# Attention block: initialisation of the augmented K rows moved to another engine, query-buffer release reordered between engines, and scratch DRAM tensors re-dimensioned by batch, across the three phases

A Trainium2 kernel in raw Bass, reviewed for correctness before it was run.

## The reference

~~~python
import numpy as np
import jax
import jax.numpy as jnp
def _softmax(x, axis=-1):
    return jax.nn.softmax(x, axis=axis)
def _gelu(x):
    return jax.nn.gelu(x, approximate=True)
def _silu(x):
    return jax.nn.silu(x)
def _sigmoid(x):
    return jax.nn.sigmoid(x)
def _layernorm(x, axis=-1, eps=1e-05):
    m = jnp.mean(x, axis=axis, keepdims=True)
    v = jnp.var(x, axis=axis, keepdims=True)
    return (x - m) / jnp.sqrt(v + eps)
def _scatter_add(tgt, idx, src, axis=0):
    return tgt.at[idx].add(src)
def _segment_sum(src, seg, n):
    return jax.ops.segment_sum(src, seg, n)
kernel_name = 'mk_cond_resid_d1_seqx_r2_ea1cd0'
def setup_inputs(seed: int=0):
    np.random.seed(seed)
    _w = jnp.asarray
    def _rec_inputs():
        import jax
        import jax.numpy as jnp
        _rk = jax.random.key(seed)
        x = 7.22e-05 + 1 * jax.random.normal(jax.random.fold_in(_rk, 1), (2, 2048, 512), jnp.float32)
        _lenS = 2048 - jax.random.randint(jax.random.fold_in(_rk, 7), (2,), 0, max(1, 2048 // 4) + 1, jnp.int32)
        _lenS2 = 2048 - jax.random.randint(jax.random.fold_in(_rk, 8), (2,), 0, max(1, 2048 // 4) + 1, jnp.int32)
        cond_256 = 0.000887014 + 1.03683 * jax.random.normal(jax.random.fold_in(_rk, 11), (2, 128), jnp.float32)
        return (x, cond_256)
    x, cond_256 = _rec_inputs()
    def _L0_cond_setup():
        import jax, jax.numpy as jnp
        import numpy as np
        D_MODEL = 512
        D_T = 128
        N_HEADS = 16
        HIDDEN = 4 * D_MODEL
        EPS = 1e-06
        def _tc_rmsnorm(x, t, gw, gb, bw, bb):
            g = (t @ gw.T + gb)[:, None, :]
            b = (t @ bw.T + bb)[:, None, :]
            inv_rms = jax.lax.rsqrt(jnp.mean(x * x, axis=-1, keepdims=True) + EPS)
            return g * x * inv_rms + b
        def _attention(x, Wq, Wk, Wv, Wo):
            B, L, D = x.shape
            H = N_HEADS
            dh = D // H
            scale = np.sqrt(dh).astype(np.float32)
            q = (x @ Wq.T).reshape(B, L, H, dh)
            k = (x @ Wk.T).reshape(B, L, H, dh)
            v = (x @ Wv.T).reshape(B, L, H, dh)
            attn = jnp.einsum('blhd,bmhd->bhlm', q, k) / scale
            p = jax.nn.softmax(attn, axis=-1)
            o = jnp.einsum('bhlm,bmhd->blhd', p, v).reshape(B, L, D)
            return o @ Wo.T
        def _swiglu(x, gate_w, hid_w, out_w):
            return jax.nn.silu(x @ gate_w.T) * (x @ hid_w.T) @ out_w.T
        key = jax.random.key(seed)
        ks = jax.random.split(key, 20)
        B, L = (8, 512)
        s_d = 1.0 / np.sqrt(D_MODEL)
        s_t = 1.0 / np.sqrt(D_T)
        s_h = 1.0 / np.sqrt(HIDDEN)
        return {'x': jax.random.normal(ks[0], (B, L, D_MODEL), jnp.float32), 't': jax.random.normal(ks[1], (B, D_T), jnp.float32), 'Wq': jax.random.normal(ks[2], (D_MODEL, D_MODEL), jnp.float32) * s_d, 'Wk': jax.random.normal(ks[3], (D_MODEL, D_MODEL), jnp.float32) * s_d, 'Wv': jax.random.normal(ks[4], (D_MODEL, D_MODEL), jnp.float32) * s_d, 'Wo': jax.random.normal(ks[5], (D_MODEL, D_MODEL), jnp.float32) * s_d, 'g1w': jax.random.normal(ks[6], (D_MODEL, D_T), jnp.float32) * s_t, 'g1b': jnp.ones((D_MODEL,), jnp.float32), 'b1w': jax.random.normal(ks[7], (D_MODEL, D_T), jnp.float32) * s_t, 'b1b': jnp.zeros((D_MODEL,), jnp.float32), 'g2w': jax.random.normal(ks[8], (D_MODEL, D_T), jnp.float32) * s_t, 'g2b': jnp.ones((D_MODEL,), jnp.float32), 'b2w': jax.random.normal(ks[9], (D_MODEL, D_T), jnp.float32) * s_t, 'b2b': jnp.zeros((D_MODEL,), jnp.float32), 'gate_w': jax.random.normal(ks[10], (HIDDEN, D_MODEL), jnp.float32) * s_d, 'hid_w': jax.random.normal(ks[11], (HIDDEN, D_MODEL), jnp.float32) * s_d, 'out_w': jax.random.normal(ks[12], (D_MODEL, HIDDEN), jnp.float32) * s_h}
    _L0_cond_all = _L0_cond_setup()
    _L0_cond_in = {k: v for k, v in _L0_cond_all.items() if k in ('Wq', 'Wk', 'Wv', 'Wo', 'g1w', 'g1b', 'b1w', 'b1b', 'g2w', 'g2b', 'b2w', 'b2b', 'gate_w', 'hid_w', 'out_w')}
    del _L0_cond_all
    return {'x': x, 'cond_256': cond_256, 'L0_cond_Wq': _L0_cond_in['Wq'], 'L0_cond_Wk': _L0_cond_in['Wk'], 'L0_cond_Wv': _L0_cond_in['Wv'], 'L0_cond_Wo': _L0_cond_in['Wo'], 'L0_cond_g1w': _L0_cond_in['g1w'], 'L0_cond_g1b': _L0_cond_in['g1b'], 'L0_cond_b1w': _L0_cond_in['b1w'], 'L0_cond_b1b': _L0_cond_in['b1b'], 'L0_cond_g2w': _L0_cond_in['g2w'], 'L0_cond_g2b': _L0_cond_in['g2b'], 'L0_cond_b2w': _L0_cond_in['b2w'], 'L0_cond_b2b': _L0_cond_in['b2b'], 'L0_cond_gate_w': _L0_cond_in['gate_w'], 'L0_cond_hid_w': _L0_cond_in['hid_w'], 'L0_cond_out_w': _L0_cond_in['out_w']}
def reference(x, cond_256, L0_cond_Wq, L0_cond_Wk, L0_cond_Wv, L0_cond_Wo, L0_cond_g1w, L0_cond_g1b, L0_cond_b1w, L0_cond_b1b, L0_cond_g2w, L0_cond_g2b, L0_cond_b2w, L0_cond_b2b, L0_cond_gate_w, L0_cond_hid_w, L0_cond_out_w):
    import jax
    import jax.numpy as jnp
    def _L0_cond_ref(x, t, Wq, Wk, Wv, Wo, g1w, g1b, b1w, b1b, g2w, g2b, b2w, b2b, gate_w, hid_w, out_w):
        import jax, jax.numpy as jnp
        import numpy as np
        D_MODEL = 512
        D_T = 128
        N_HEADS = 16
        HIDDEN = 4 * D_MODEL
        EPS = 1e-06
        def _tc_rmsnorm(x, t, gw, gb, bw, bb):
            g = (t @ gw.T + gb)[:, None, :]
            b = (t @ bw.T + bb)[:, None, :]
            inv_rms = jax.lax.rsqrt(jnp.mean(x * x, axis=-1, keepdims=True) + EPS)
            return g * x * inv_rms + b
        def _attention(x, Wq, Wk, Wv, Wo):
            B, L, D = x.shape
            H = N_HEADS
            dh = D // H
            scale = np.sqrt(dh).astype(np.float32)
            q = (x @ Wq.T).reshape(B, L, H, dh)
            k = (x @ Wk.T).reshape(B, L, H, dh)
            v = (x @ Wv.T).reshape(B, L, H, dh)
            attn = jnp.einsum('blhd,bmhd->bhlm', q, k) / scale
            p = jax.nn.softmax(attn, axis=-1)
            o = jnp.einsum('bhlm,bmhd->blhd', p, v).reshape(B, L, D)
            return o @ Wo.T
        def _swiglu(x, gate_w, hid_w, out_w):
            return jax.nn.silu(x @ gate_w.T) * (x @ hid_w.T) @ out_w.T
        x = x + _attention(_tc_rmsnorm(x, t, g1w, g1b, b1w, b1b), Wq, Wk, Wv, Wo)
        return x + _swiglu(_tc_rmsnorm(x, t, g2w, g2b, b2w, b2b), gate_w, hid_w, out_w)
    x = x + _L0_cond_ref(x, cond_256, L0_cond_Wq, L0_cond_Wk, L0_cond_Wv, L0_cond_Wo, L0_cond_g1w, L0_cond_g1b, L0_cond_b1w, L0_cond_b1b, L0_cond_g2w, L0_cond_g2b, L0_cond_b2w, L0_cond_b2b, L0_cond_gate_w, L0_cond_hid_w, L0_cond_out_w)
    return x
_drawn_inputs = setup_inputs
def setup_inputs(seed=0):
    import zlib
    import numpy as np
    out = dict(_drawn_inputs(seed))
    spreads = {'L0_cond_g1b': (1.0, 0.2),
     'L0_cond_b1b': (0.0, 0.1),
     'L0_cond_g2b': (1.0, 0.2),
     'L0_cond_b2b': (0.0, 0.1)}
    factors = {}
    for name, (base, spread) in spreads.items():
        noise = np.random.default_rng([zlib.crc32(name.encode()), seed]).standard_normal(out[name].shape)
        drawn = base * np.exp(spread * noise) if base else spread * noise
        out[name] = jnp.asarray(drawn.astype(out[name].dtype))
    for name, factor in factors.items():
        out[name] = (out[name] * factor).astype(out[name].dtype)
    return out
~~~

## The kernel before

This version failed with a data race:

~~~text
RaceCondition: Serialization hazard (Pool instruction with Q7 core 0 writing SBUF partitions 96-111 then Pool instruction with Q7 core 6 writing SBUF partitions 96-111): the earlier instruction is Pool instruction #17 and engine Pool is only synchronized with Pool instructions through #16 when the current instruction issues; two Q7 cores both reading, or both writing, the same 16 SBUF partitions at the same time can corrupt data and hang the Pool engine (seen on trn2 hardware). Make the Pool engine wait for the earlier instruction's completion before it issues the current one.
Earlier instruction:
I-2075 :  PL Memset out=[dt.float32@p2_k_stat_set+786432:[[8192, 2], [1, 8192]]] mode=Const constant=1065353216  update:S[p2_aug_ones]++1
Current instruction:
I-2086 :  PL TensorCopy out=[dt.float32@p2_v_stat_set:[[2048, 128], [1, 128]]] in=[dt.float32@p2_v_next_set:[[4096, 128], [1, 128]]]  update:S[p2_v_copied]++1
~~~

Parts that the change does not touch are left out, as marked.

~~~python
from contextlib import ExitStack
import concourse.bass as bass
from concourse import mybir
F32 = mybir.dt.float32
F32R = mybir.dt.float32r
ALU = mybir.AluOpType
ACT = mybir.ActivationFunctionType
AX_X = mybir.AxisListType.X
P = 128
B, L, D, HEADS, HIDDEN = 2, 2048, 512, 16, 2048
DH = D // HEADS
TOKENS = B * L
CH = 512
CHUNKS = TOKENS // CH
CPB = L // CH
KT = D // P
HG = P // DH
GROUPS = HEADS // HG
EPS = 1e-6
SCALE = 1.0 / float(DH) ** 0.5
PASSES = ((0, 0), (0, 1), (1, 0))
NORM = 3 + KT
class Rig:
    def __init__(self, nc, ctx, tag):
        self.nc, self.ctx, self.tag = nc, ctx, tag
    def sb(self, name, shape, dt=F32):
        return self.ctx.enter_context(self.nc.sbuf_tensor(f"{self.tag}_{name}", shape, dt))
    def ps(self, name, shape, dt=F32):
        return self.ctx.enter_context(self.nc.psum_tensor(f"{self.tag}_{name}", shape, dt))
    def sem(self, name):
        return self.ctx.enter_context(self.nc.semaphore(f"{self.tag}_{name}"))
def project(nc, xT, cT, wT, modT, mod_bias, ones_in, qk_scr, v_scr, mod):
    QK = 2 * GROUPS
    TILES = QK + CH // P
    BANKS = 6
    SLOTS = 4
    VSLOTS = 2
    with ExitStack() as ctx:
# ... lines 39 to 51 left out
        out_qk = rig.sb("out_qk", [P, SLOTS, 2, CH])
        out_v = rig.sb("out_v", [P, VSLOTS, D])
        tile = rig.ps("tile", [P, BANKS, CH])
        ss = rig.ps("ss", [P, CH])
# ... lines 56 to 63 left out
        sq_ready = rig.sem("sq_ready")
        ss_ready = rig.sem("ss_ready")
        rms_ready = rig.sem("rms_ready")
        norm_step = rig.sem("norm_step")
        h_hi = rig.sem("h_hi")
        h_ready = rig.sem("h_ready")
        tile_ready = rig.sem("tile_ready")
        tile_hi = rig.sem("tile_hi")
        tile_free = rig.sem("tile_free")
        qk_stored = [rig.sem(f"qk_stored{i}") for i in range(SLOTS)]
        v_stored = [rig.sem(f"v_stored{i}") for i in range(VSLOTS)]
        with nc.Block() as block:
            @block.gpsimd
            def _(pool):
                def load_x(c, par):
                    pool.dma_start(xc[:, par, :, :], xT[:, c, :, :].rearrange("k p t -> p k t")
                                   ).then_inc(x_in[par], 16)
                load_x(0, 0)
                pool.dma_start(ones[:, :], ones_in[:, :]).then_inc(consts_in, 16)
                pool.dma_start(cond[:, :], cT[:, :]).then_inc(consts_in, 16)
                pool.dma_start(bias[:, :, :, :], mod_bias[:, :, :, :]).then_inc(consts_in, 16)
                pool.dma_start(mod_w[:, :, :], modT[:, :, :]).then_inc(consts_in, 16)
                load_x(1, 1)
                with pool.Fori(1, CHUNKS // 2) as it:
                    for par in range(2):
                        c = it * 2 + par
                        pool.wait_ge(h_ready, c - 1)
                        load_x(c, par)
            @block.sync
            def _(sp):
                for j in range(3):
                    sp.dma_start(w_raw[:, j, :, :], wT[j].rearrange("(k p) n -> p k n", p=P)
                                 ).then_inc(weights_in, 16)
                with sp.Fori(0, CHUNKS) as c:
                    for k in range(TILES):
                        sp.wait_ge(tile_free, c * TILES + BANKS + k + 1)
                        if k < QK:
                            for part in range(2):
                                sp.dma_start(qk_scr[k % 2, part, k // 2, c, :, :],
                                             out_qk[:, k % SLOTS, part, :]
                                             ).then_inc(qk_stored[k % SLOTS], 16)
                        else:
                            j = k - QK
                            sp.dma_start(v_scr[c, j, :, :], out_v[:, j % VSLOTS, :]
                                         ).then_inc(v_stored[j % VSLOTS], 16)
                for s in range(SLOTS):
                    sp.wait_ge(qk_stored[s], 32 * (QK // SLOTS) * CHUNKS)
                for s in range(VSLOTS):
                    sp.wait_ge(v_stored[s], 16 * (TILES - QK) // VSLOTS * CHUNKS)
            @block.scalar
            def _(act):
                def square(c, par, x_count):
                    act.wait_ge(x_in[par], x_count)
                    act.wait_ge(ss_ready, c)
                    act.activation(sq[:, :, :], xc[:, par, :, :], ACT.Square).then_inc(sq_ready, 1)
                def root(c):
                    act.wait_ge(ss_ready, c + 1)
                    act.activation(rms[:, :], ss[:, :], ACT.Sqrt, scale=1.0 / D, bias=EPS
                                   ).then_inc(rms_ready, 1)
                def norm_hi(c, par):
                    act.wait_ge(norm_step, (c + 1) * NORM)
                    act.activation(h[:, par, 0, :, :], xc[:, par, :, :], ACT.Copy
                                   ).then_inc(h_hi, 1)
                def chunk(c, par, x_count, norm_next):
                    if norm_next:
                        square(c + 1, 1 - par, x_count)
                    for k in range(QK):
                        act.wait_ge(tile_ready, c * TILES + k + 1)
                        act.wait_ge(qk_stored[k % SLOTS],
                                    c * (32 * (QK // SLOTS)) + 32 * (k // SLOTS))
                        act.activation(out_qk[:, k % SLOTS, 0, :].bitcast(F32R),
                                       tile[:, k % BANKS, :], ACT.Copy).then_inc(tile_hi, 1)
                        if norm_next and k == 3:
                            root(c + 1)
                    if norm_next:
                        norm_hi(c + 1, 1 - par)
                act.wait_ge(x_in[0], 16)
                act.activation(sq[:, :, :], xc[:, 0, :, :], ACT.Square).then_inc(sq_ready, 1)
                act.wait_ge(weights_in, 48)
                for j in range(3):
                    act.activation(w_part[:, 0, j, :, :], w_raw[:, j, :, :], ACT.Copy
                                   ).then_inc(weight_hi, 1)
                root(0)
                norm_hi(0, 0)
                with act.Fori(0, CHUNKS // 2 - 1) as it:
                    chunk(it * 2, 0, it * 16 + 16, True)
                    chunk(it * 2 + 1, 1, it * 16 + 32, True)
                chunk(CHUNKS - 2, 0, 16 * (CHUNKS // 2), True)
                chunk(CHUNKS - 1, 1, None, False)
            @block.vector
            def _(dve):
# ... lines 155 to 176 left out
                def chunk(c, par, norm_next):
# ... lines 178 to 186 left out
                    for k in range(QK, TILES):
                        j = k - QK
                        dve.wait_ge(tile_ready, c * TILES + k + 1)
                        dve.wait_ge(v_stored[j % VSLOTS],
                                    c * (16 * (TILES - QK) // VSLOTS) + 16 * (j // VSLOTS))
                        dve.tensor_copy(out_v[:, j % VSLOTS, :], tile[:, k % BANKS, :]
                                        ).then_inc(tile_free, 1)
                dve.wait_ge(mod_sums, 1)
# ... lines 195 to 203 left out
                norm_lo(0, 0)
                with dve.Fori(0, CHUNKS // 2 - 1) as it:
                    chunk(it * 2, 0, True)
                    chunk(it * 2 + 1, 1, True)
                chunk(CHUNKS - 2, 0, True)
                chunk(CHUNKS - 1, 1, False)
            @block.tensor
            def _(pe):
# ... lines 212 to 246 left out
                pe.wait_ge(weights_split, 3)
                with pe.Fori(0, CHUNKS // 2 - 1) as it:
                    chunk(it * 2, 0, True)
                    chunk(it * 2 + 1, 1, True)
                chunk(CHUNKS - 2, 0, True)
                chunk(CHUNKS - 1, 1, False)
def attend(nc, qk_scr, v_scr, o_scr, ones_in, ident_in):
    STAGES = B * GROUPS * CPB
    MT = L // P
    QT = CH // P
    KC = L // CH
    ROWS = 3 * DH
    AUG = ROWS + 2
    MAXMM = HG * QT * KC
    SLOT = MAXMM + 2
    UNITS = 8
    UPS = 2 * MT
    KV_DMAS = 3 * HG + 1
    with ExitStack() as ctx:
        rig = Rig(nc, ctx, "p2")
        q_stat = rig.sb("q_stat", [ROWS, HG, CH], F32R)
        q_mov = rig.sb("q_mov", [AUG, 2, HG, CH], F32R)
        k_mov = rig.sb("k_mov", [ROWS, 2, HG, L], F32R)
        k_stat = rig.sb("k_stat", [AUG, HG, L], F32R)
        v_next = rig.sb("v_next", [P, 2, MT, P])
        v_stat = rig.sb("v_stat", [P, MT, P])
        prob = rig.sb("prob", [P, UNITS, 2, CH])
        part = rig.sb("part", [P, HG * QT, KC])
        negmax = rig.sb("negmax", [P, HG * QT])
        negmax_part = rig.sb("negmax_part", [P, 2, HG * QT])
        rows = rig.sb("rows", [HG * QT, 2, P])
        recip = rig.sb("recip", [P, CH])
        o_sb = rig.sb("o_sb", [P, CH])
        ones = rig.sb("ones", [P, DH])
        ident = rig.sb("ident", [P, P])
        sT = rig.ps("sT", [P, 2, 2, CH])
        smax = rig.ps("smax", [P, 2, CH])
        o_ps = rig.ps("o_ps", [P, CH])
        den = rig.ps("den", [P, CH])
        consts_in = rig.sem("consts_in")
        aug_ones = rig.sem("aug_ones")
        kv_in = rig.sem("kv_in")
        q_in = [rig.sem(f"q_in{h}") for h in range(HG)]
        q_copied = rig.sem("q_copied")
        k_copied = rig.sem("k_copied")
        v_copied = rig.sem("v_copied")
        smax_ready = rig.sem("smax_ready")
        smax_free = rig.sem("smax_free")
        negmax_step = rig.sem("negmax_step")
        rows_in = rig.sem("rows_in")
        sT_ready = rig.sem("sT_ready")
        exp_done = rig.sem("exp_done")
        pv_done = rig.sem("pv_done")
        recip_ready = rig.sem("recip_ready")
        o_ready = rig.sem("o_ready")
        o_stored = rig.sem("o_stored")
        PV0 = UNITS // 2
        with nc.Block() as block:
            @block.sync
            def _(sp):
                def load_kv(bg):
                    g, c0 = bg % GROUPS, bg // GROUPS * CPB
                    for r, src in enumerate((0, 0, 1)):
                        for h in range(HG):
                            sp.dma_start(
                                k_mov[r * DH:(r + 1) * DH, bg % 2, h, :].bitcast(F32)
                                .rearrange("p (c t) -> p c t", c=CPB),
                                qk_scr[1, src, g, bass.ds(c0, CPB), h * DH:(h + 1) * DH, :]
                                .rearrange("c p t -> p c t")).then_inc(kv_in, 16)
                    for_v = v_scr[bass.ds(c0, CPB), :, :, bass.ds(g * P, P)]
                    sp.dma_start(v_next[:, bg % 2, :, :].rearrange("p (c j) d -> p c j d", c=CPB),
                                 for_v.rearrange("c j p d -> p c j d")).then_inc(kv_in, 16)
                def load_q(bg, ch, h):
                    g, c = bg % GROUPS, bg // GROUPS * CPB + ch
                    for r, src in enumerate((0, 1, 0)):
                        sp.dma_start(q_stat[r * DH:(r + 1) * DH, h, :].bitcast(F32),
                                     qk_scr[0, src, g, c, h * DH:(h + 1) * DH, :]
                                     ).then_inc(q_in[h], 16)
                def group(bg, last):
                    for ch in range(CPB):
                        s = bg * CPB + ch
                        if ch == 0 and not last:
                            copies = sp.snap(s * MT)
                            sp.wait_ge(kv_in, bg * (16 * KV_DMAS) + 16 * KV_DMAS)
                            sp.wait_ge(v_copied, copies)
                            load_kv(bg + 1)
                        for h in range(HG):
                            if last and ch == CPB - 1:
                                break
                            used = sp.snap(s * SLOT + (h + 1) * QT * KC)
                            copied = sp.snap(s * HG + h + 1)
                            sp.wait_ge(smax_ready, used)
                            sp.wait_ge(q_copied, copied)
                            if ch < CPB - 1:
                                load_q(bg, ch + 1, h)
                            else:
                                load_q(bg + 1, 0, h)
                        sp.wait_ge(smax_free, s * SLOT + 2 + SLOT)
                        for r in range(2):
                            sp.dma_start(
                                q_mov[ROWS + r:ROWS + r + 1, s % 2, :, :].bitcast(F32)
                                .rearrange("o h (q t) -> o (h q) t", q=QT),
                                rows[:, r, :]).then_inc(rows_in, 16)
                load_kv(0)
                for h in range(HG):
                    load_q(0, 0, h)
                sp.dma_start(ones[:, :], ones_in[:, 0:DH]).then_inc(consts_in, 16)
                sp.dma_start(ident[:, :], ident_in[:, :]).then_inc(consts_in, 16)
                with sp.Fori(0, B * GROUPS - 1) as bg:
                    group(bg, False)
                group(B * GROUPS - 1, True)
            @block.gpsimd
            def _(pool):
                def copies(s, first):
                    for h in range(HG):
                        pool.wait_ge(q_in[h], s * 48 + 48)
                        if not first:
                            pool.wait_ge(sT_ready, s * UPS - UPS)
                        pool.tensor_copy(q_mov[0:ROWS, s % 2, h, :],
                                         q_stat[:, h, :].bitcast(F32)).then_inc(q_copied, 1)
                    pool.wait_ge(kv_in, s // CPB * (16 * KV_DMAS) + 16 * KV_DMAS)
                    par = s // CPB % 2
                    for i in range(MT):
                        if not first:
                            pool.wait_ge(sT_ready, s * UPS - UPS + 2 * i + 2)
                        pool.tensor_copy(k_stat[0:ROWS, :, i * P:(i + 1) * P],
                                         k_mov[:, par, :, i * P:(i + 1) * P].bitcast(F32)
                                         ).then_inc(k_copied, 1)
                        if not first:
                            pool.wait_ge(pv_done, s * MT - MT + PV0 + i + 1)
                        pool.tensor_copy(v_stat[:, i, :], v_next[:, par, i, :]
                                         ).then_inc(v_copied, 1)
                def store_o(bg, ch):
                    pool.dma_start(o_scr[bg % GROUPS, bg // GROUPS * CPB + ch, :, :], o_sb[:, :]
                                   ).then_inc(o_stored, 16)
                pool.memset(k_stat[ROWS:AUG, :, :].bitcast(F32), 1.0).then_inc(aug_ones, 1)
                copies(0, True)
                with pool.Fori(1, STAGES) as s:
                    copies(s, False)
                    pool.wait_ge(o_ready, s)
                    store_o((s - 1) // CPB, (s - 1) % CPB)
                pool.wait_ge(o_ready, STAGES)
                store_o(B * GROUPS - 1, CPB - 1)
                pool.wait_ge(o_stored, 16 * STAGES)
            @block.scalar
            def _(act):
                act.sem_inc(exp_done, 2)
                with act.Fori(0, STAGES) as s:
                    for n in range(UPS):
                        act.wait_ge(sT_ready, s * UPS + n + 1)
                        act.wait_ge(pv_done, s * MT + n // 2 + 1)
                        act.activation(prob[:, n % UNITS, :, :], sT[:, n % 2, :, :], ACT.Exp,
                                       scale=SCALE).then_inc(exp_done, 1)
            @block.vector
            def _(dve):
                dve.sem_inc(smax_free, 2)
                def maxima(s):
                    for k in range(MAXMM):
                        dve.wait_ge(smax_ready, s * SLOT + k + 1)
                        dve.tensor_reduce(part[:, k // KC, k % KC:k % KC + 1], smax[:, k % 2, :],
                                          AX_X, ALU.max).then_inc(smax_free, 1)
                    dve.wait_ge(smax_free, s * SLOT + 2 + MAXMM)
                    dve.tensor_reduce(negmax[:, :], part[:, :, :], AX_X, ALU.max, negate=True
                                      ).then_inc(negmax_step, 1)
                    dve.wait_ge(negmax_step, s * 3 + 1)
                    dve.tensor_copy(negmax_part[:, 0, :].bitcast(F32R), negmax[:, :]
                                    ).then_inc(negmax_step, 1)
                    dve.wait_ge(negmax_step, s * 3 + 2)
                    dve.tensor_tensor(negmax_part[:, 1, :], negmax[:, :],
                                      negmax_part[:, 0, :], ALU.subtract).then_inc(negmax_step, 1)
                    dve.wait_ge(rows_in, s * 32)
                    for r in range(2):
                        dve.wait_ge(smax_ready, s * SLOT + MAXMM + r + 1)
                        dve.tensor_copy(rows[:, r, :], smax[0:HG * QT, r, 0:P]
                                        ).then_inc(smax_free, 1)
                def output(s):
                    dve.wait_ge(pv_done, s * MT + PV0 + MT)
                    dve.reciprocal(recip[:, :], den[:, :]).then_inc(recip_ready, 1)
                    dve.wait_ge(recip_ready, s + 1)
                    dve.wait_ge(o_stored, s * 16)
                    dve.tensor_tensor(o_sb[:, :], o_ps[:, :], recip[:, :], ALU.mult
                                      ).then_inc(o_ready, 1)
                maxima(0)
                with dve.Fori(1, STAGES) as s:
                    maxima(s)
                    output(s - 1)
                output(STAGES - 1)
            @block.tensor
            def _(pe):
                MAX_STEPS = 14
                def scores_T(s, i, pair):
                    n = 2 * i + pair
                    pe.wait_ge(exp_done, s * UPS + n + 1)
                    for j in range(2):
                        h = 2 * pair + j
                        mm = pe.matmul(sT[:, n % 2, j, :], k_stat[:, h, i * P:(i + 1) * P],
                                       q_mov[:, s % 2, h, :], start=True, stop=True)
                    mm.then_inc(sT_ready, 1)
                def scores_for_max(s, k):
                    h, q, kc = k // (QT * KC), k // KC % QT, k % KC
                    if k % (QT * KC) == 0:
                        pe.wait_ge(q_in[h], s * 48 + 48)
                    pe.wait_ge(smax_free, s * SLOT + k + 1)
                    pe.matmul(smax[:, k % 2, :], q_stat[:, h, q * P:(q + 1) * P],
                              k_mov[:, s // CPB % 2, h, kc * CH:(kc + 1) * CH],
                              start=True, stop=True).then_inc(smax_ready, 1)
                def transpose_max(s):
                    pe.wait_ge(negmax_step, s * 3 + 3)
                    for r in range(2):
                        pe.wait_ge(smax_free, s * SLOT + MAXMM + r + 1)
                        pe.transpose(smax[0:HG * QT, r, 0:P], negmax_part[:, r, :], ident[:, :]
                                     ).then_inc(smax_ready, 1)
                def times_v(s, i):
                    pe.wait_ge(exp_done, s * UPS + 2 + 2 * i + 2)
                    pe.wait_ge(v_copied, s * MT + i + 1)
                    if i == 0:
                        pe.wait_ge(o_ready, s)
                    for lhs, out in ((v_stat, o_ps), (None, den)):
                        for h in range(HG):
                            cols = slice(h * DH, (h + 1) * DH)
                            stat = ones[:, :] if lhs is None else lhs[:, i, cols]
                            mm = pe.matmul(out[cols, :], stat,
                                           prob[:, (2 * i + h // 2) % UNITS, h % 2, :],
                                           start=(i == 0), stop=(i == MT - 1))
                    mm.then_inc(pv_done, 1)
                def stage(s, with_max, with_softmax):
                    if with_max:
                        pe.wait_ge(kv_in, s // CPB * (16 * KV_DMAS) + 16 * KV_DMAS)
                    if with_softmax:
                        pe.wait_ge(rows_in, s * 32)
                        pe.wait_ge(q_copied, s * HG)
                    for i in range(MT):
                        ks = list(range(MAXMM * i // MAX_STEPS,
                                        min(MAXMM * (i + 1) // MAX_STEPS, MAXMM)))
                        for pair in range(2):
                            if with_softmax:
                                if pair == 0:
                                    pe.wait_ge(k_copied, s * MT - MT + i + 1)
                                scores_T(s - 1, i, pair)
                            if with_max:
                                half = (len(ks) + 1) // 2
# ... lines 488 to 493 left out
                    if with_softmax:
                        times_v(s - 1, MT - 1)
                pe.sem_inc(pv_done, PV0)
                pe.wait_ge(consts_in, 32)
                pe.wait_ge(aug_ones, 1)
                stage(0, True, False)
                with pe.Fori(1, STAGES) as s:
                    stage(s, True, True)
                stage(STAGES, False, True)
def feed(nc, xT, woT, w_blocks, ones_in, o_scr, out, mod):
    HB = 2 * P
    NB = HIDDEN // HB
    HT = HB // P
    WIDTH = 2 * KT * HB + HT * D
    TPB = CPB * HT
    ITER = 2 * TPB
    with ExitStack() as ctx:
# ... lines 511 to 515 left out
        w_part = rig.sb("w_part", [P, 2, 2, WIDTH], F32R)
        o_raw = rig.sb("o_raw", [P, KT, CH])
        x1 = rig.sb("x1", [P, KT, CH])
        rms = rig.sb("rms", [P, CH])
# ... lines 520 to 526 left out
        wo_raw = w_raw[:, 0:KT * D].rearrange("p (k n) -> p k n", k=KT)
        def gate_up(parity, part, which, kt, ht):
            at = (which * KT + kt) * HB + ht * P
            return w_part[:, parity, part, at:at + P]
        def down(parity, part, ht, f):
            at = 2 * KT * HB + ht * D + f * P
            return w_part[:, parity, part, at:at + P]
        consts_in = rig.sem("consts_in")
        wo_hi = rig.sem("wo_hi")
        wo_split = rig.sem("wo_split")
        x_in = [rig.sem(f"x_in{c}") for c in range(CPB)]
        o_in = rig.sem("o_in")
        o_hi = rig.sem("o_hi")
        o_split = rig.sem("o_split")
        proj_ready = rig.sem("proj_ready")
        x1_ready = rig.sem("x1_ready")
        y_init = rig.sem("y_init")
        sq_ready = rig.sem("sq_ready")
        ss_ready = rig.sem("ss_ready")
        rms_ready = rig.sem("rms_ready")
        norm_step = rig.sem("norm_step")
        h_hi = rig.sem("h_hi")
        h_ready = rig.sem("h_ready")
        w_in = rig.sem("w_in")
        w_hi = rig.sem("w_hi")
        w_split = rig.sem("w_split")
        gu_ready = rig.sem("gu_ready")
        silu_done = rig.sem("silu_done")
        gu_free = rig.sem("gu_free")
        a_hi = rig.sem("a_hi")
        a_ready = rig.sem("a_ready")
        down_done = rig.sem("down_done")
        y_added = rig.sem("y_added")
        y_stored = rig.sem("y_stored")
        with nc.Block() as block:
            @block.sync
            def _(sp):
                def load_o(b, ch):
                    sp.dma_start(o_raw[:, :, :], o_scr[:, b * CPB + ch, :, :]
                                 .rearrange("g p t -> p g t")).then_inc(o_in, 16)
                sp.dma_start(ones[:, :], ones_in[:, :]).then_inc(consts_in, 16)
                sp.dma_start(wo_raw, woT.rearrange("(k p) n -> p k n", p=P)
                             ).then_inc(consts_in, 16)
                with sp.Fori(0, B) as b:
                    sp.wait_ge(y_stored, b * (16 * CPB))
                    for ch in range(CPB):
                        sp.wait_ge(o_split, b * CPB + ch)
                        load_o(b, ch)
                        sp.dma_start(y[:, ch, :, :], xT[:, b * CPB + ch, :, :]
                                     .rearrange("k p t -> p k t")).then_inc(x_in[ch], 16)
                    with sp.Fori(0, NB) as j:
                        sp.wait_ge(ss_ready, b * CPB + CPB)
                        sp.wait_ge(w_split, b * NB + j)
                        sp.dma_start(w_raw[:, :], w_blocks[j, :, :]).then_inc(w_in, 16)
                    sp.wait_ge(y_added, b * (NB * CPB) + NB * CPB)
                    for ch in range(CPB):
                        sp.dma_start(out[:, b * CPB + ch, :, :].rearrange("k p t -> p k t"),
                                     y[:, ch, :, :]).then_inc(y_stored, 16)
                sp.wait_ge(y_stored, B * CPB * 16)
            @block.gpsimd
            def _(pool):
                with pool.Fori(0, B * NB) as w:
                    pool.wait_ge(w_in, w * 16 + 16)
                    pool.wait_ge(down_done, w * TPB)
                    pool.tensor_copy(w_part[:, w % 2, 0, :], w_raw[:, :]).then_inc(w_hi, 1)
                    pool.wait_ge(w_hi, w + 1)
                    pool.tensor_tensor(w_part[:, w % 2, 1, :], w_raw[:, :],
                                       w_part[:, w % 2, 0, :].bitcast(F32), ALU.subtract
                                       ).then_inc(w_split, 1)
            @block.scalar
            def _(act):
                def o_hi_part(b, ch):
                    act.wait_ge(o_in, (b * CPB + ch) * 16 + 16)
                    act.activation(h[:, 0, ch, :, :], o_raw[:, :, :], ACT.Copy).then_inc(o_hi, 1)
                act.wait_ge(consts_in, 32)
                act.activation(wo_part[:, 0, :, :], wo_raw, ACT.Copy).then_inc(wo_hi, 1)
                act.wait_ge(wo_split, 1)
                with act.Fori(0, B) as b:
                    act.wait_ge(down_done, b * (NB * TPB) + TPB)
                    act.wait_ge(w_split, b * NB)
                    o_hi_part(b, 0)
                    for ch in range(CPB):
                        c = b * CPB + ch
                        if ch + 1 < CPB:
                            o_hi_part(b, ch + 1)
# ... lines 612 to 631 left out
            def _(dve):
                dve.sem_inc(gu_free, 2)
                dve.sem_inc(a_ready, 2)
                def o_lo_part(b, ch):
                    dve.wait_ge(o_hi, b * CPB + ch + 1)
                    dve.tensor_tensor(h[:, 1, ch, :, :], o_raw[:, :, :],
                                      h[:, 0, ch, :, :].bitcast(F32), ALU.subtract
                                      ).then_inc(o_split, 1)
                def add_y(done, t):
                    dve.wait_ge(down_done, done + TPB + t + 1)
# ... lines 642 to 697 left out
            def _(pe):
                pe.sem_inc(down_done, TPB)
                def project_o(b, ch):
                    c, at = b * CPB + ch, 4 * ((ch + 1) % 2)
                    pe.wait_ge(o_split, c + 1)
                    if ch == 0:
                        pe.wait_ge(y_added, b * (NB * CPB))
# ... lines 705 to 731 left out
                    mm.then_inc(gu_ready, 1)
                def down_tile(done, t, added):
                    parity, ht = t // TPB, t % HT
                    pe.wait_ge(a_ready, done + t + 3)
                    if ht == 0:
                        pe.wait_ge(y_added, added + t // HT)
                    for f in range(KT):
                        for n, (stat, mov) in enumerate(PASSES):
                            mm = pe.matmul(bank[:, 4 + f, :], down(parity, stat, ht, f),
                                           a[:, t % 2, mov, :], start=(ht == 0 and n == 0),
                                           stop=(ht == HT - 1 and n == 2))
                    mm.then_inc(down_done, 1)
                pe.wait_ge(consts_in, 32)
                pe.wait_ge(wo_split, 1)
                with pe.Fori(0, B) as b:
                    project_o(b, 0)
                    for ch in range(CPB):
                        c = b * CPB + ch
                        if ch + 1 < CPB:
                            project_o(b, ch + 1)
                        pe.wait_ge(sq_ready, c + 1)
                        pe.wait_ge(x1_ready, c + 1)
                        for k in range(KT):
                            mm = pe.matmul(bank[:, 4 * ((ch + 1) % 2), :], ones[:, :], sq[:, k, :],
                                           start=(k == 0), stop=(k == KT - 1))
                        mm.then_inc(ss_ready, 1)
                    with pe.Fori(0, NB // 2) as hp:
                        pe.wait_ge(h_ready, b * CPB + CPB)
                        done = (b * (NB // 2) + hp) * ITER
                        added = (b * (NB // 2) + hp) * (ITER // HT)
                        for t in range(ITER):
                            if t % TPB == 0:
                                pe.wait_ge(w_split, b * NB + hp * 2 + t // TPB + 1)
                            tile(done, t)
                            if t > 0:
                                down_tile(done, t - 1, added)
                        down_tile(done, ITER - 1, added)
def build(nc, xT, cT, wT, modT, mod_bias, woT, w_blocks, ones_in, ident_in, out):
    qk_scr = nc.dram_tensor("qk_scr", (2, 2, GROUPS, CHUNKS, P, CH), F32).ap()
    v_scr = nc.dram_tensor("v_scr", (CHUNKS, CH // P, P, D), F32).ap()
    o_scr = nc.dram_tensor("o_scr", (GROUPS, CHUNKS, P, CH), F32).ap()
    with nc.sbuf_tensor("mod", [P, B, 4, KT], F32) as mod:
        project(nc, xT, cT, wT, modT, mod_bias, ones_in, qk_scr, v_scr, mod)
        attend(nc, qk_scr, v_scr, o_scr, ones_in, ident_in)
        feed(nc, xT, woT, w_blocks, ones_in, o_scr, out, mod)
def kernel(**inputs):
    import numpy as np
    import concourse.bacc as bacc
    from concourse import mybir as mb
    from concourse.bass_utils import run_bass_kernel_spmd as run
    def w(name):
        return np.asarray(inputs["L0_cond_" + name])
    def features_first(v):
        return v.reshape(CHUNKS, CH, KT, P).transpose(2, 0, 3, 1)
    def vector(name):
        return w(name).reshape(KT, P).T
    blocks, hb = 8, 256
    gate = w("gate_w").T.reshape(KT, P, blocks, hb).transpose(2, 1, 0, 3)
    hid = w("hid_w").T.reshape(KT, P, blocks, hb).transpose(2, 1, 0, 3)
    down = w("out_w").T.reshape(blocks, hb // P, P, D).transpose(0, 2, 1, 3)
    bias = np.stack([vector(n) for n in ("g1b", "b1b", "g2b", "b2b")], axis=1)
    arrays = {
        "xT": features_first(np.asarray(inputs["x"])),
        "cT": np.asarray(inputs["cond_256"]).T,
        "wT": np.stack([w(n).T for n in ("Wq", "Wk", "Wv")]),
        "modT": np.stack([w(n).T for n in ("g1w", "b1w", "g2w", "b2w")], axis=1),
        "mod_bias": np.stack([bias, bias], axis=1),
        "woT": w("Wo").T,
        "w_blocks": np.concatenate([v.reshape(blocks, P, -1) for v in (gate, hid, down)], axis=2),
        "ones": np.ones((P, P), np.float32),
        "ident": np.eye(P, dtype=np.float32),
    }
    nc = bacc.Bacc("TRN2", target_bir_lowering=False, num_devices=1)
    arrays = {f"in_{k}": np.ascontiguousarray(v) for k, v in arrays.items()}
    args = [nc.dram_tensor(k, v.shape, mb.dt.from_np(v.dtype), kind="ExternalInput").ap()
            for k, v in arrays.items()]
    out = nc.dram_tensor("out", (KT, CHUNKS, P, CH), F32, kind="ExternalOutput").ap()
    build(nc, *args, out)
    got = run(nc, [arrays], core_ids=[0]).results[0]["out"]
    return np.ascontiguousarray(got.transpose(1, 3, 0, 2)).reshape(B, L, D)
~~~

## The change

The change removes the hazard between Pool cores by letting VectorE write the two rows of ones in `k_stat`, so that every remaining Pool compute instruction starts at partition 0. It also lightens the SP queue. The scratch tensors gain an explicit batch dimension so that addresses need less arithmetic, the snapped registers go away, and the wait on `q_copied` moves from SP to TensorE, which passes the ordering on through `smax_ready`. A wait on `o_split` that other waits already imply is dropped for the first chunk of each batch.

~~~diff
--- before.py
+++ after.py
@@ -98,14 +98,14 @@
                     for k in range(TILES):
                         sp.wait_ge(tile_free, c * TILES + BANKS + k + 1)
                         if k < QK:
                             for part in range(2):
-                                sp.dma_start(qk_scr[k % 2, part, k // 2, c, :, :],
+                                sp.dma_start(qk_scr[k % 2, part, k // 2, c // CPB, c % CPB, :, :],
                                              out_qk[:, k % SLOTS, part, :]
                                              ).then_inc(qk_stored[k % SLOTS], 16)
                         else:
                             j = k - QK
-                            sp.dma_start(v_scr[c, j, :, :], out_v[:, j % VSLOTS, :]
+                            sp.dma_start(v_scr[c // CPB, c % CPB * (CH // P) + j, :, :], out_v[:, j % VSLOTS, :]
                                          ).then_inc(v_stored[j % VSLOTS], 16)
                 for s in range(SLOTS):
                     sp.wait_ge(qk_stored[s], 32 * (QK // SLOTS) * CHUNKS)
                 for s in range(VSLOTS):
@@ -304,40 +304,36 @@
         with nc.Block() as block:
             @block.sync
             def _(sp):
                 def load_kv(bg):
-                    g, c0 = bg % GROUPS, bg // GROUPS * CPB
+                    g, b = bg % GROUPS, bg // GROUPS
                     for r, src in enumerate((0, 0, 1)):
                         for h in range(HG):
                             sp.dma_start(
                                 k_mov[r * DH:(r + 1) * DH, bg % 2, h, :].bitcast(F32)
                                 .rearrange("p (c t) -> p c t", c=CPB),
-                                qk_scr[1, src, g, bass.ds(c0, CPB), h * DH:(h + 1) * DH, :]
+                                qk_scr[1, src, g, b, :, h * DH:(h + 1) * DH, :]
                                 .rearrange("c p t -> p c t")).then_inc(kv_in, 16)
-                    for_v = v_scr[bass.ds(c0, CPB), :, :, bass.ds(g * P, P)]
-                    sp.dma_start(v_next[:, bg % 2, :, :].rearrange("p (c j) d -> p c j d", c=CPB),
-                                 for_v.rearrange("c j p d -> p c j d")).then_inc(kv_in, 16)
+                    sp.dma_start(v_next[:, bg % 2, :, :],
+                                 v_scr[b, :, :, bass.ds(g * P, P)].rearrange("i p d -> p i d")
+                                 ).then_inc(kv_in, 16)
                 def load_q(bg, ch, h):
-                    g, c = bg % GROUPS, bg // GROUPS * CPB + ch
-                    for r, src in enumerate((0, 1, 0)):
+                    g, b = bg % GROUPS, bg // GROUPS
+                    for r, src in ((1, 1), (0, 0), (2, 0)):
                         sp.dma_start(q_stat[r * DH:(r + 1) * DH, h, :].bitcast(F32),
-                                     qk_scr[0, src, g, c, h * DH:(h + 1) * DH, :]
+                                     qk_scr[0, src, g, b, ch, h * DH:(h + 1) * DH, :]
                                      ).then_inc(q_in[h], 16)
                 def group(bg, last):
                     for ch in range(CPB):
                         s = bg * CPB + ch
                         if ch == 0 and not last:
-                            copies = sp.snap(s * MT)
                             sp.wait_ge(kv_in, bg * (16 * KV_DMAS) + 16 * KV_DMAS)
-                            sp.wait_ge(v_copied, copies)
+                            sp.wait_ge(v_copied, s * MT)
                             load_kv(bg + 1)
                         for h in range(HG):
                             if last and ch == CPB - 1:
                                 break
-                            used = sp.snap(s * SLOT + (h + 1) * QT * KC)
-                            copied = sp.snap(s * HG + h + 1)
-                            sp.wait_ge(smax_ready, used)
-                            sp.wait_ge(q_copied, copied)
+                            sp.wait_ge(smax_ready, s * SLOT + (h + 1) * QT * KC)
                             if ch < CPB - 1:
                                 load_q(bg, ch + 1, h)
                             else:
                                 load_q(bg + 1, 0, h)
@@ -376,11 +372,10 @@
                             pool.wait_ge(pv_done, s * MT - MT + PV0 + i + 1)
                         pool.tensor_copy(v_stat[:, i, :], v_next[:, par, i, :]
                                          ).then_inc(v_copied, 1)
                 def store_o(bg, ch):
-                    pool.dma_start(o_scr[bg % GROUPS, bg // GROUPS * CPB + ch, :, :], o_sb[:, :]
+                    pool.dma_start(o_scr[bg % GROUPS, bg // GROUPS, ch, :, :], o_sb[:, :]
                                    ).then_inc(o_stored, 16)
-                pool.memset(k_stat[ROWS:AUG, :, :].bitcast(F32), 1.0).then_inc(aug_ones, 1)
                 copies(0, True)
                 with pool.Fori(1, STAGES) as s:
                     copies(s, False)
                     pool.wait_ge(o_ready, s)
@@ -425,8 +420,9 @@
                     dve.wait_ge(recip_ready, s + 1)
                     dve.wait_ge(o_stored, s * 16)
                     dve.tensor_tensor(o_sb[:, :], o_ps[:, :], recip[:, :], ALU.mult
                                       ).then_inc(o_ready, 1)
+                dve.memset(k_stat[ROWS:AUG, :, :].bitcast(F32), 1.0).then_inc(aug_ones, 1)
                 maxima(0)
                 with dve.Fori(1, STAGES) as s:
                     maxima(s)
                     output(s - 1)
@@ -445,8 +441,10 @@
                 def scores_for_max(s, k):
                     h, q, kc = k // (QT * KC), k // KC % QT, k % KC
                     if k % (QT * KC) == 0:
                         pe.wait_ge(q_in[h], s * 48 + 48)
+                    if k % (QT * KC) == QT * KC - 1:
+                        pe.wait_ge(q_copied, s * HG + h + 1)
                     pe.wait_ge(smax_free, s * SLOT + k + 1)
                     pe.matmul(smax[:, k % 2, :], q_stat[:, h, q * P:(q + 1) * P],
                               k_mov[:, s // CPB % 2, h, kc * CH:(kc + 1) * CH],
                               start=True, stop=True).then_inc(smax_ready, 1)
@@ -561,17 +559,18 @@
         with nc.Block() as block:
             @block.sync
             def _(sp):
                 def load_o(b, ch):
-                    sp.dma_start(o_raw[:, :, :], o_scr[:, b * CPB + ch, :, :]
+                    sp.dma_start(o_raw[:, :, :], o_scr[:, b, ch, :, :]
                                  .rearrange("g p t -> p g t")).then_inc(o_in, 16)
                 sp.dma_start(ones[:, :], ones_in[:, :]).then_inc(consts_in, 16)
                 sp.dma_start(wo_raw, woT.rearrange("(k p) n -> p k n", p=P)
                              ).then_inc(consts_in, 16)
                 with sp.Fori(0, B) as b:
                     sp.wait_ge(y_stored, b * (16 * CPB))
                     for ch in range(CPB):
-                        sp.wait_ge(o_split, b * CPB + ch)
+                        if ch > 0:
+                            sp.wait_ge(o_split, b * CPB + ch)
                         load_o(b, ch)
                         sp.dma_start(y[:, ch, :, :], xT[:, b * CPB + ch, :, :]
                                      .rearrange("k p t -> p k t")).then_inc(x_in[ch], 16)
                     with sp.Fori(0, NB) as j:
@@ -766,11 +765,11 @@
                             if t > 0:
                                 down_tile(done, t - 1, added)
                         down_tile(done, ITER - 1, added)
 def build(nc, xT, cT, wT, modT, mod_bias, woT, w_blocks, ones_in, ident_in, out):
-    qk_scr = nc.dram_tensor("qk_scr", (2, 2, GROUPS, CHUNKS, P, CH), F32).ap()
-    v_scr = nc.dram_tensor("v_scr", (CHUNKS, CH // P, P, D), F32).ap()
-    o_scr = nc.dram_tensor("o_scr", (GROUPS, CHUNKS, P, CH), F32).ap()
+    qk_scr = nc.dram_tensor("qk_scr", (2, 2, GROUPS, B, CPB, P, CH), F32).ap()
+    v_scr = nc.dram_tensor("v_scr", (B, L // P, P, D), F32).ap()
+    o_scr = nc.dram_tensor("o_scr", (GROUPS, B, CPB, P, CH), F32).ap()
     with nc.sbuf_tensor("mod", [P, B, 4, KT], F32) as mod:
         project(nc, xT, cT, wT, modT, mod_bias, ones_in, qk_scr, v_scr, mod)
         attend(nc, qk_scr, v_scr, o_scr, ones_in, ident_in)
         feed(nc, xT, woT, w_blocks, ones_in, o_scr, out, mod)
~~~

## The check

The check is the build for the chip, then a run in the instruction-level simulator with its race detector on. The run must end, and the outputs must be finite and agree with the reference within bounds. The ways it can end:

A. it passes
B. a data race: two accesses to the same memory (SBUF, PSUM or DRAM) that nothing orders, a PSUM bank conflict among them
C. a semaphore race: a wait that different increments can meet, or an increment or clear that is not ordered with a wait and can change what the wait sees
D. deadlock or hang: instructions wait on each other for ever, whether the build finds the cycle, the simulator stops, or the run times out
E. NaN or inf turns up in an output or on the way
F. wrong values: finite, but they differ from the reference by more than the check allows
G. a read of memory that was never written or still holds another tile's data, or an access out of bounds
H. the build refuses the kernel: no space, an operand or instruction that the hardware rules do not allow, or a check of the builder such as low-precision accumulation
I. the chip stops the program with an error

## The review, before the run

**The reported hazard.** The Pool memset began at partition 96, so core 0 wrote partitions that core 6 writes in the `v_stat` copy. The Trainium skill's GPSIMD Engine Reference says consecutive Pool instructions are no barrier between cores. The remaining Pool compute writes `q_mov[0:ROWS…]`, `k_stat[0:ROWS…]`, `v_stat[:, i, :]` and `w_part[:, …]`. All start at partition 0, so each core keeps its own 16 partitions. The dependent `w_part` pair waits with `pool.wait_ge(w_hi, w + 1)`.

**Ones rows.** `dve.memset(k_stat[ROWS:AUG…])` increments `aug_ones` before `maxima(0)` and waits on nothing. PE holds at `pe.wait_ge(aug_ones, 1)` before any stage. Pool never writes rows 96 and 97. Safe.

**`q_stat` reuse (least trust).** SP overwrites head h after only `smax_ready >= s*66 + (h+1)*16`.
- PE readers: the matmul with k = 16h+15 makes that increment, and PE completes in order.
- Pool reader: before that matmul PE runs `pe.wait_ge(q_copied, s * HG + h + 1)`. The order is therefore Pool copy, PE, SP.
- `project` already relies on such a chain, since SP sees ACT's half of `out_qk` only through DVE's `tile_free`.
- `q_in[h]` gains 48 per stage. Both of its waiters have passed before the next three DMAs are issued, so no wait can be met by the wrong DMA.

**Deadlock from the new PE wait.** At stage s, k = 15 falls at i = 3.
- Pool must have finished `copies(s-1)` and seen `o_ready >= s-1`.
- Those copies need `sT_ready` and `pv_done` from PE stage s-1 only.
- `output(s-2)` follows `maxima(s-1)`, also fed by PE stage s-1.
- `copies(s)` for q needs `sT_ready >= (s-1)*32`, reached in stage s-1, and `q_in[h] >= 48(s+1)`, issued by SP during stage s-1.
- Nothing waits on a later part of PE stage s. At s = 0 Pool waits only for DMAs.

**K and V buffers.** `load_kv(bg+1)` waits for `v_copied >= s*16`, which covers Pool's readers. The previous stage's `smax_ready` wait for h = 3 covers PE's readers of `k_mov`. `kv_in` reaches 208 per group, and the next group is not issued before that.

**PSUM.** `sT` 4, `smax` 2, `o_ps` 1 and `den` 1 make 8 banks. SLOT = 66 is even, so `smax` parity holds across stages, and the initial 2 on `smax_free` matches two banks. The four heads in `o_ps` use different quadrants. The Trainium skill's PSUM page makes the clear per bank and quadrant, so their starts do not disturb each other.

**`prob` slots.** `pv_done` starts at 4 and there are 8 units. Unit n waits until tile i-4 is consumed. Correct.

**Scratch layout.** `c // CPB` is 0..1 and `c % CPB` is 0..3. The `v_scr` index peaks at 3*4+3 = 15 of 16.
- `v_scr[b, i, p]` is token 128i+p, matching column tile i of `k_stat`.
- The K source is [32, 4, 512] and the V source is [128, 16, 128]; both equal their destinations.
- The reordered `load_q` pairs still put hi, lo, hi in rows 0, 1, 2, matching K's hi, hi, lo.
- `o_scr[:, b, ch]` gives [128, 4, 512] for `o_raw`.
- The operators in these indices were already used on loop values.

**Feed.** Dropping the wait at ch = 0 leaves `y_stored` and the previous batch's `y_added`. DVE's additions follow its `o_lo_part`, and PE waited on `o_split` before the work that leads to them. `o_raw` is therefore free, and all earlier `o_in` increments have been consumed.

**Numerics.** The arithmetic and its values are unchanged.

**Remaining doubt.** The earlier run stopped early in `attend`, so the rest of it and all of `feed` have no result here, and some of their lines are not shown.

Chances: A 0.70, B 0.10, C 0.03, D 0.05, E 0.01, F 0.05, G 0.02, H 0.03, I 0.01.

Forecast: A

## The result

The version passed the check.

## Why

**Pool cores.** The earlier run decides this place. It named the memset of the two ones rows, "Q7 core 0 writing SBUF partitions 96-111", against a Pool copy into `v_stat` whose core 6 writes those partitions. That memset is now `dve.memset(k_stat[ROWS:AUG, :, :].bitcast(F32), 1.0).then_inc(aug_ones, 1)`. Every Pool compute instruction that is left starts at partition 0 (`q_mov[0:ROWS, …]`, `k_stat[0:ROWS, …]`, `v_stat[:, i, :]`, `w_part[:, …]`), so each core keeps the same 16 partitions from one instruction to the next. VectorE writes rows 96 and 97 and Pool writes rows 0 to 95. PE reads all 98 only after `pe.wait_ge(aug_ones, 1)`. Moving the memset without that increment would have left PE waiting for ever; dropping the wait as well would have left the order between the ones rows and PE's first read to VectorE's program order and its later increments, such as the `smax_free` that PE waits for.

**`q_stat` reuse.** Pool and PE both read head h, and SP then overwrites it after waiting on `smax_ready` alone. PE carries Pool's progress: `pe.wait_ge(q_copied, s * HG + h + 1)` stands before the matmul with k = 16h + 15, and that matmul raises `smax_ready` to s·66 + 16(h + 1), the value SP waits for. With `s * HG + h` in that wait, Pool's copy of head h would be unordered with SP's load. The same would follow from placing the wait one matmul later.

**No cycle from the new wait.** In PE's code for stage s, k = 15 falls at i = 3, where the list is k = 13 to 17. The Pool copies it waits for need `sT_ready` of (s − 1)·32, which PE reaches in stage s − 1, and loads that SP issues during stage s − 1. Before them Pool needs `copies(s-1)` and `o_ready` of s − 1, and both are fed by PE stage s − 1. Had the q copies needed a score that PE computes after i = 3 of stage s, the two engines would have waited on each other.

**K and V halves.** `load_kv(bg + 1)` follows `sp.wait_ge(v_copied, s * MT)` with s = 4·bg, so Pool has finished with the half being overwritten. SP's wait on `smax_ready` for the last head of the previous stage covers PE's reads of `k_mov`.

**Scratch layout.** Writer and readers agree. `c // CPB` runs over 0 and 1, and `c % CPB * (CH // P) + j` reaches at most 3·4 + 3 = 15 of 16. Leaving out the factor 4 would have sent several tiles to one address. The reordered pairs `((1, 1), (0, 0), (2, 0))` still put hi, lo, hi in the three row blocks, matching K's hi, hi, lo.

**`o_split` in the feed phase.** For the first batch the dropped wait asked for 0. For the second, `sp.wait_ge(y_added, b * (NB * CPB) + NB * CPB)` in the first batch stands in. PE waits for each `o_split` in `project_o` before the down matmuls, and VectorE's `add_y` waits for `down_done`; the rest of its body is among the lines left out.

**Not settled.** Several edits were made together, and only the memset is tied to a reported failure. Whether the others were needed is not run. Some lines of all three phases are left out, so their part in the pass rests on the run alone.

## On a chip

The pass covers the simulator's model of order and values; no run on a chip is shown. The Trainium skill's page "VectorE: DVE Perf Modes" reports a trn2 fault in which a high rate of semaphore increments from one engine can deadlock another. This kernel attaches an increment to almost every VectorE, ScalarE and Pool instruction shown, and nothing shown says whether the simulator models that fault.

## The review in hindsight

The forecast was right. The deciding step was to follow `q_stat` through three engines: "The order is therefore Pool copy, PE, SP." It matched the threshold in PE's new wait with the matmul that makes SP's count, instead of treating the vanished SP wait as lost protection. The second useful step was to place k = 15 at i = 3 and show that nothing on Pool's side needs a later part of that stage.

The review also checked that all remaining Pool compute starts at partition 0, including the two instructions of the feed phase, and so did not stop at the one pair in the tool message. The margin it kept, 0.30 over the other letters, was tied to the unreached rest of the kernel and the unseen lines, which is a fair place for it. No step in it is contradicted by the result.

## What to carry to other kernels

When Pool instructions follow one another without waits, compare their start partitions: in the run above, an instruction that starts at partition 96 had core 0 write the partitions that core 6 writes in one that starts at 0. When a wait moves from one engine to another, find the instruction whose increment the old waiter still sees, and check that the moved wait stands before it with the same threshold. Then check that what the new waiter waits for needs nothing from later in its own program.
